# A change to a kernel

A Trainium2 kernel in raw Bass. Each change is traced through the code before it is run; then its result is given, and at the end why.

## The kernel

This version passes the check below. Parts that the changes do not touch are left out, as marked.

~~~python
from contextlib import ExitStack
import concourse.bass as bass
from concourse import mybir
F32 = mybir.dt.float32
F32R = mybir.dt.float32r
ALU = mybir.AluOpType
ACT = mybir.ActivationFunctionType
AX = mybir.AxisListType
P = 128
B = 32
UP, LOW, SELF = range(3)
HI, LO = range(2)
TERMS = [(HI, HI), (LO, HI), (HI, LO)]
NEGMAX, EXPSUM, ADJSUM, DENOM, DIAG, COLS = range(6)
ATTN_EPS = 1e-10
GNN_EPS = 1e-12
OUT_EPS = 1e-5
MOST = 3.4e38
def graph_block(nc: bass.Bass, xT: bass.AP, x: bass.AP, adj: bass.AP, WT: bass.AP, bias: bass.AP,
                gain_cols: bass.AP, shift_cols: bass.AP, gain_row: bass.AP, shift_row: bass.AP, out: bass.AP):
    G, N, D = x.shape
    C = D // P
    assert N == P and D == C * P and G % 4 == 0 and G >= 16
    SCALE = float(D) ** -0.5
    FIRST, LAST = 8, G - 4
    UNROLL = 4
    END = G + 5
    with ExitStack() as ctx:
        def sb(name, shape, dtype=F32):
            return ctx.enter_context(nc.sbuf_tensor(name, shape, dtype))
# ... lines 31 to 34 left out
        w_raw = sb("w_raw", [P, 2, 3, C, D])
        w = sb("w", [P, 2, 3, 2, C, D], F32R)
        bias_all = sb("bias_all", [P, 2, 3, D])
        gain1 = sb("gain1", [P, C])
        shift1 = sb("shift1", [P, C])
        gain2 = sb("gain2", [P, D])
        shift2 = sb("shift2", [P, D])
        ident = sb("ident", [P, P])
        ident_r = sb("ident_r", [P, P], F32R)
        sides = sb("sides", [P, 2, P])
        neg_half = sb("neg_half", [P, 1])
        xt_raw = sb("xt_raw", [P, 2, C, N])
        xn = sb("xn", [P, 2, D])
        adj_tile = [sb("adj_layer1", [P, 2, N]), sb("adj_layer2", [P, 2, N])]
        hT = [sb("hT_layer1", [P, 2, 2, C, N], F32R), sb("hT_layer2", [P, 2, 2, C, N], F32R)]
        cross = [sb(f"cross{k}", [P, N], F32R) for k in (1, 2)]
        U = [sb(f"scores{k}", [P, N]) for k in (1, 2)]
        A = [sb(f"attn{k}", [P, N]) for k in (1, 2)]
        diag_scratch = [sb(f"diag_scratch{k}", [P, N]) for k in (1, 2)]
        AT = [sb(f"attnT{k}", [P, 2, N]) for k in (1, 2)]
        AT_split = [sb(f"attnT_split{k}", [P, 2, 2, N], F32R) for k in (1, 2)]
        A_blocks = sb("attn_blocks", [P, 2, 2, N])
        AT_whole = sb("attnT_whole", [P, 2, N])
        rows_blocks = sb("rows_blocks", [P, D])
        rowsT = sb("rowsT", [P, C, N])
        proj = [sb(f"proj{k}", [P, 3, D]) for k in (1, 2)]
        proj_split = [sb(f"proj_split{k}", [P, 2, 2, D], F32R) for k in (1, 2)]
# ... lines 62 to 72 stand in the diff
        o = sb("o", [P, 2, D])
        p_proj = bank("p_proj", [P, 3, 512])
        p_gather = [bank("p_gather1", [P, 512]), bank("p_gather2", [P, 512])]
        p_score = [bank("p_score1", [P, 4, N]), bank("p_score2", [P, 4, N])]
        E = [p_score[0][:, 2, :], p_score[1][:, 2, :]]
        p_rows = bank("p_rows", [P, 4, N])
        p_attnT = p_rows[:, 3, :]
# ... lines 80 to 86 stand in the diff
        s_const = sem("s_const")
        s_xt = [sem("s_xt_even"), sem("s_xt_odd")]
        s_xn = [sem("s_xn_even"), sem("s_xn_odd")]
        s_adj = [[sem("s_adj1_even"), sem("s_adj1_odd")], [sem("s_adj2_even"), sem("s_adj2_odd")]]
        s_out = [sem("s_out_even"), sem("s_out_odd")]
        s_attn_out = [sem("s_attn_out_even"), sem("s_attn_out_odd")]
        s_attn_in = [sem("s_attn_in_even"), sem("s_attn_in_odd")]
        s_rows_out = [sem("s_rows_out_even"), sem("s_rows_out_odd")]
# ... lines 95 to 103 left out
        s_lo = per_layer("s_lo")
        s_parts = per_layer("s_parts")
        s_score = per_layer("s_score")
        s_cross = per_layer("s_cross")
        s_negmax = per_layer("s_negmax")
        s_exp = per_layer("s_exp")
        s_attn = per_layer("s_attn")
        s_diag = per_layer("s_diag")
        s_denom2 = per_layer("s_denom2")
        s_attn_blocks = per_layer("s_attn_blocks")
        s_attnT = sem("s_attnT")
        s_side = per_layer("s_side")
        s_side_hi = per_layer("s_side_hi")
        s_side_lo = per_layer("s_side_lo")
# ... lines 118 to 122 left out
        s_proj_lo = per_layer("s_proj_lo")
        s_gather = per_layer("s_gather")
        s_whole = per_layer("s_whole")
        s_stats = per_layer("s_stats")
        s_moments = per_layer("s_moments")
        s_veps = per_layer("s_veps")
        s_rstd = per_layer("s_rstd")
        s_nbias = sem("s_nbias")
        s_normed = sem("s_normed")
        s_rows_blocks = sem("s_rows_blocks")
        s_normedT = sem("s_normedT")
        s_relu = sem("s_relu")
        s_scaled = sem("s_scaled")
        s_shifted = sem("s_shifted")
        s_y = sem("s_y")
# ... lines 138 to 143 left out
        def live(i, b):
            return not isinstance(i, int) or 0 <= b < G
        def done(eng, s, b):
            if not isinstance(b, int) or b >= 0:
                eng.wait_ge(s, b + 1)
        def moved(eng, pair, b, slot):
# ... lines 150 to 158 stand in the diff
            first = 0 if live(i, i + 1) and not direct(i, 0, i + 1) else 1
            last = 2 if live(i, i - 3) and not direct(i, 1, i - 3) else 1
            return first, last
        def done_apart(eng, s, b):
            count = b + 1 if isinstance(b, int) else eng.snap(b + 1)
            eng.wait_ge(s_setup, 5)
            eng.wait_ge(s, count)
        def low_projections(op, eng, k, b):
            done(eng, s_proj_hi[k], b)
            op.tensor_tensor(proj_split[k][:, LO], proj[k][:, UP:LOW + 1, :],
# ... lines 169 to 174 stand in the diff
            for i in range(FIRST):
                iteration(i, i % 2)
            with eng.Fori(FIRST, LAST - UNROLL + 1, UNROLL) as i:
                for n in range(UNROLL):
# ... lines 179 to 186 stand in the diff
            for b in (0, 1, 2):
                if b == 2:
                    done(sp, s_lo[0], 0)
                sp.dma_start(xt_raw[:, b % 2], xT[b]).then_inc(s_xt[b % 2], 16)
                if b == 0:
                    for which in range(3):
                        sp.dma_start(w_raw[:, 0, which], WT[0, :, which]).then_inc(s_w[0][which], 16)
                if b < 2:
                    sp.dma_start(adj_tile[0][:, b], adj[b]).then_inc(s_adj[0][b], 16)
                if b == 1:
                    sp.dma_start(bias_all[:, 0], bias[0].partition_broadcast(P)).then_inc(s_bias[0], 16)
                    for which in range(3):
                        sp.dma_start(w_raw[:, 1, which], WT[1, :, which]).then_inc(s_w[1][which], 16)
                    sp.dma_start(bias_all[:, 1], bias[1].partition_broadcast(P)).then_inc(s_bias[1], 16)
                    sp.dma_start(gain1[:], gain_cols).then_inc(s_const, 16)
                    sp.dma_start(shift1[:], shift_cols).then_inc(s_const, 16)
                    sp.dma_start(gain2[:], gain_row.partition_broadcast(P)).then_inc(s_const, 16)
# ... lines 204 to 216 stand in the diff
            def load_attn(i, slot):
# ... lines 218 to 231 stand in the diff
                                 blocks[s][:, first:last]).then_inc(s_attn_in[slot], 16)
# ... lines 233 to 247 stand in the diff
            sp.dma_start(adj_tile[0][:, 0], adj[2]).then_inc(s_adj[0][0], 16)
            def iteration(i, p):
                q = 1 - p
                if live(i, i + 3):
                    done(sp, s_lo[0], i + 1)
                    sp.dma_start(xt_raw[:, q], xT[i + 3]).then_inc(s_xt[q], 16)
                if live(i, i - 1):
                    done(sp, s_attn[1], i - 3)
                    sp.dma_start(adj_tile[1][:, q], adj[i - 1]).then_inc(s_adj[1][q], 16)
                if live(i, i - 1) and not direct_rows(i, i - 1):
                    store_rows(i - 1, q)
                store_attn(i, p)
                if live(i, i - 3):
# ... lines 261 to 267 stand in the diff
                    sp.dma_start(adj_tile[0][:, q], adj[i + 3]).then_inc(s_adj[0][q], 16)
                if live(i, i - 5):
                    done(sp, s_o, i - 5)
                    sp.dma_start(out[i - 5], o[:, q]).then_inc(s_out[q], 16)
            run(sp, iteration)
            moved(sp, s_out, G - 2, 0)
            moved(sp, s_out, G - 1, 1)
        @block.tensor
        def _(pe):
            def score_step(k, slot, n):
                return nc.tensor.matmul(p_score[k][:, HI:LO + 1, :], hT[k][:, slot, HI, n, :],
                                        hT[k][:, slot, HI:LO + 1, n, :], start=(n == 0), stop=(n == C - 1))
            def project_step(k, slot, which, n):
                c, (mv, st) = n // 3, TERMS[n % 3]
                return nc.tensor.matmul(p_proj[:, which, 0:D], hT[k][:, slot, st, c, :],
                                        w[:, k, which, mv, c, :], start=(n == 0), stop=(n == 8))
            def project_and_score(i, k, b, slot, other, b_other, slot_other, b_before, first, last_part,
                                  b_gather=None):
                project, score = live(i, b), live(i, b_other)
                if project:
                    before, b_last = (1 - k, b_before) if live(i, b_before) else (k, b - 1)
                    done(pe, s_biased[before], b_last)
                for n in range(18):
                    if project:
                        if isinstance(b, int) and b == 0 and n % 3 == 0:
                            pe.wait_ge(s_w_lo[k], n // 3 + 1)
                        last = project_step(k, slot, UP + n // 9, n % 9)
                    if score and n == first:
                        done(pe, s_lo[other], b_other)
                        done(pe, s_diag[other], b_other - 1)
                    if score and n >= first and (n - first) % 2 == 0 and (n - first) // 2 < C:
                        step = score_step(other, slot_other, (n - first) // 2)
                        if (n - first) // 2 == C - 1:
                            step.then_inc(s_parts[other], 1)
                    if b_gather is not None and n == 16:
                        gather(k, b_gather)
                    if score and n == last_part:
                        done(pe, s_cross[other], b_other)
                        nc.tensor.matmul(p_score[other][:, HI, :], cross[other][:], ident_r[:], start=False,
                                         stop=True, skip_group_check=True).then_inc(s_score[other], 1)
                if project:
                    last.then_inc(s_proj[k], 1)
                    if direct(i, k, b):
                        done(pe, s_attn[k], b)
                        if k == 1:
                            done(pe, s_lo[1], G - 1)
                        nc.tensor.transpose(p_attnT, A[k][:], ident[:]).then_inc(s_attnT, 1)
                    done(pe, s_self_biased[before], b_last)
                    if isinstance(b, int) and b == 0:
                        pe.wait_ge(s_w_lo[k], 3 * C)
                    for n in range(9):
                        last = project_step(k, slot, SELF, n)
                    last.then_inc(s_self[k], 1)
# ... lines 321 to 330 stand in the diff
            pe.wait_ge(s_setup, 5)
            pe.wait_ge(s_ident_r, 1)
            pe.wait_ge(s_ident_p, 2)
# ... lines 334 to 354 stand in the diff
        @block.vector
        def _(dve):
            def row_moments(k, b, slot):
                done(dve, s_self_biased[k], b)
# ... lines 359 to 398 stand in the diff
                nc.vector.bn_aggr(moments[:, 2], stats6[:, 2]).then_inc(s_y_moments, 1)
                done(dve, s_y_moments, b)
                nc.vector.tensor_scalar(veps[:, 2:3], moments[:, 2, 1:2], OUT_EPS, None, ALU.add)
                nc.vector.tensor_scalar(neg_mean[:, 2:3], moments[:, 2, 0:1], -1.0, None,
                                        ALU.mult).then_inc(s_y_veps, 1)
            def low_rows(b, slot):
                done(dve, s_hi[1], b)
                nc.vector.tensor_tensor(hT[1][:, slot, LO], relu_T, hT[1][:, slot, HI].bitcast(F32),
                                        ALU.subtract).then_inc(s_lo[1], 1)
            def add_bias(k, b, sides_too):
                if isinstance(b, int) and b == 0:
                    dve.wait_ge(s_bias[k], 16)
                if sides_too:
                    done(dve, s_proj[k], b)
                    nc.vector.tensor_tensor(proj[k][:, UP:LOW + 1, :], p_proj[:, UP:LOW + 1, 0:D],
                                            bias_all[:, k, UP:LOW + 1, :], ALU.add).then_inc(s_biased[k], 1)
                else:
                    done(dve, s_self[k], b)
                    nc.vector.tensor_tensor(proj[k][:, SELF, :], p_proj[:, SELF, 0:D],
                                            bias_all[:, k, SELF, :], ALU.add).then_inc(s_self_biased[k], 1)
# ... lines 419 to 442 stand in the diff
                dve.wait_ge(s_w_hi[k][which], 1)
                nc.vector.tensor_tensor(w[:, k, which, LO], w_raw[:, k, which],
                                        w[:, k, which, HI].bitcast(F32), ALU.subtract).then_inc(s_w_lo[k], C)
            dve.wait_ge(s_setup, 5)
            nc.vector.tensor_copy(ident_r[:], ident[:]).then_inc(s_ident_r, 1)
            for k in range(2):
                nc.vector.tensor_copy(ident_p[k], ident[:]).then_inc(s_ident_p, 1)
            dve.wait_ge(s_ident_p, 2)
            dve.wait_ge(s_w[0][UP], 16)
            for c in range(C):
                nc.vector.tensor_copy(w[:, 0, UP, HI, c], w_raw[:, 0, UP, c]).then_inc(s_w_hi[0][UP], 1)
                dve.wait_ge(s_w_hi[0][UP], c + 1)
                nc.vector.tensor_tensor(w[:, 0, UP, LO, c], w_raw[:, 0, UP, c],
                                        w[:, 0, UP, HI, c].bitcast(F32), ALU.subtract).then_inc(s_w_lo[0], 1)
            low_weights(0, LOW)
            done(dve, s_score[0], 0)
            scaled_scores(0, 0, 0)
            low_weights(0, SELF)
            mask(0, 0, 0, 0)
# ... lines 462 to 520 stand in the diff
            def cross_scores(k, b):
                done(act, s_parts[k], b)
# ... lines 523 to 530 stand in the diff
                nc.scalar.activation(AT_split[k][:, HI], AT[k][:], ACT.Copy).then_inc(s_side_hi[k], 1)
            def high_projections(k, b):
                done(act, s_biased[k], b)
                nc.scalar.activation(proj_split[k][:, HI], proj[k][:, UP:LOW + 1, :],
                                     ACT.Copy).then_inc(s_proj_hi[k], 1)
            def normalise(which, rows_in, rows_out, s_rows):
                nc.scalar.activation(rows_out, rows_in, ACT.Identity, bias=nbias[:, which:which + 1],
                                     scale=rstd[:, which:which + 1]).then_inc(s_rows, 1)
            def relu_rows(i, b, slot):
                if isinstance(i, int) and b == 0:
                    act.wait_ge(s_const, 64)
                done(act, s_lo[1], b - 1)
                if direct_rows(i, b):
                    done(act, s_normedT, 0)
                    rows_in = relu_T
                else:
                    act.wait_ge(s_rows_in[slot], (b - slot) * 32 + 64)
                    rows_in = rowsT[:]
                for c in range(C):
# ... lines 550 to 562 stand in the diff
                normalise(2, y[:], o[:, q, :], s_o)
            def high_input(b, slot):
                moved(act, s_xt, b, slot)
                done(act, s_self[0], b - 2)
                nc.scalar.activation(hT[0][:, slot, HI], xt_raw[:, slot], ACT.Copy).then_inc(s_hi[0], 1)
            def high_weights(k, which):
                act.wait_ge(s_w[k][which], 16)
                nc.scalar.activation(w[:, k, which, HI], w_raw[:, k, which],
                                     ACT.Copy).then_inc(s_w_hi[k][which], 1)
            high_input(0, 0)
            cross_scores(0, 0)
            high_weights(0, LOW)
            high_weights(0, SELF)
            exponentials(0, 0, 0)
            squared_denominators(0, 0, 0)
            def iteration(i, p):
                q = 1 - p
                if isinstance(i, int) and i == 0:
# ... lines 581 to 588 stand in the diff
                    done(act, s_nbias, i - 1)
# ... lines 590 to 618 stand in the diff
        def _(pool):
            def cut_sides(k, b):
                nc.gpsimd.tensor_tensor(AT[k][:], AT_whole[:, k].unsqueeze(1).broadcast_to([P, 2, N]), sides[:],
                                        ALU.mult).then_inc(s_side[k], 1)
            def low_sides(k, b):
                done(pool, s_side_hi[k], b)
                nc.gpsimd.tensor_tensor(AT_split[k][:, LO], AT[k][:], AT_split[k][:, HI].bitcast(F32),
                                        ALU.subtract).then_inc(s_side_lo[k], 1)
            def reciprocal_root(which):
                return nc.gpsimd.tensor_tensor(rstd[:, which:which + 1], veps[:, which:which + 1], neg_half[:],
                                               ALU.pow)
            def negative_bias(which):
                return nc.gpsimd.tensor_tensor(nbias[:, which:which + 1], neg_mean[:, which:which + 1],
                                               rstd[:, which:which + 1], ALU.mult)
            def deviation_layer1(b):
                done(pool, s_veps[0], b)
# ... lines 635 to 637 left out
            def deviation_layer2(b):
                done(pool, s_veps[1], b)
# ... lines 640 to 645 left out
            def low_input(b, slot):
                done(pool, s_hi[0], b)
                nc.gpsimd.tensor_tensor(hT[0][:, slot, LO], xt_raw[:, slot], hT[0][:, slot, HI].bitcast(F32),
                                        ALU.subtract).then_inc(s_lo[0], 1)
            nc.gpsimd.memset(ident[:], 0.0).then_inc(s_setup, 1)
# ... lines 651 to 653 left out
            nc.gpsimd.affine_select(out=ident[:], in_=ident[:], compare_op=ALU.not_equal, fill=1.0, base=0,
                                    pattern=[[-1, P]], channel_multiplier=1).then_inc(s_setup, 1)
            nc.gpsimd.affine_select(out=sides[:, UP, :], in_=sides[:, UP, :], compare_op=ALU.is_gt, fill=0.0,
                                    base=0, pattern=[[-1, P]], channel_multiplier=1).then_inc(s_setup, 1)
            nc.gpsimd.affine_select(out=sides[:, LOW, :], in_=sides[:, LOW, :], compare_op=ALU.is_gt,
# ... lines 659 to 662 left out
            def iteration(i, p):
                q = 1 - p
                if isinstance(i, int) and i == 0:
                    low_input(1, 1)
                if live(i, i - 4) and not by_vector(i, 1, i - 4):
                    low_projections(nc.gpsimd, pool, 1, i - 4)
                if attn_layers(i - 1)[0] < attn_layers(i - 1)[1]:
                    pool.wait_ge(s_attn_in[q], attn_moves(i - 1, q) * 4)
# ... lines 671 to 689 left out
def kernel(x, adj, L0_gnn_Wl, L0_gnn_bl, L0_gnn_Ws, L0_gnn_bs, L0_gnn_Wr, L0_gnn_br, L0_gnn_ln_w, L0_gnn_ln_b):
# ... lines 691 to 693 left out
    G, N, D = x.shape
    C = D // P
# ... lines 696 to 716 left out
~~~

## The check

Each version is built for the chip and then run in the instruction-level simulator with its race detector on. The run must end, and the outputs must be finite and agree with the reference within bounds. A version can fail by a data race, a semaphore race, a deadlock, NaN or inf, wrong values, a read of memory that it has not written, or a refusal by the build. The simulator fills memory that was never written with NaN and refuses most reads of bytes that still belong to an earlier tile.

## Change 1, to the kernel above

~~~diff
--- before.py
+++ after.py
@@ -62,11 +62,11 @@
         gathered = sb("gathered", [P, D])
         normed = sb("normed", [P, D])
         stats6 = sb("stats6", [P, 3, 6])
-        rows = [sb(f"rows{k}", [P, 2, COLS]) for k in (1, 2)]
+        rows = [sb(f"rows{k}", [P, 4, COLS]) for k in (1, 2)]
         y = sb("y", [P, D])
         moments = sb("moments", [P, 3, 2])
         neg_mean = sb("neg_mean", [P, 3])
-        eps_units = [sb(f"eps_units{k}", [P, 2]) for k in (1, 2)]
+        eps_units = [sb(f"eps_units{k}", [P, 4]) for k in (1, 2)]
         veps = sb("veps", [P, 3])
         rstd = sb("rstd", [P, 3])
         nbias = sb("nbias", [P, 3])
@@ -80,7 +80,10 @@
         ident_p = [p_score[0][:, 3, :], p_score[1][:, 3, :]]
         attn_mem = [nc.dram_tensor(f"attn_mem_{slot}", (P, 2, N), F32, kind="Internal").ap() for slot in range(2)]
         rows_mem = [nc.dram_tensor(f"rows_mem_{slot}", (P, D), F32, kind="Internal").ap() for slot in range(2)]
-        ctx_rows = [gathered[:], p_gather[1][:, 0:D]]
+        def home(k, b):
+            return p_gather[0] if k == 0 or isinstance(b, int) and b == G - 1 else p_gather[1]
+        def ctx_rows(k, b):
+            return gathered[:] if k == 0 else home(k, b)[:, 0:D]
         relu_T = p_rows[:, 0:C, :]
         s_w = [[sem(f"s_w{k}_{name}") for name in ("up", "low", "self")] for k in (1, 2)]
         s_bias = [sem("s_bias1"), sem("s_bias2")]
@@ -150,9 +153,9 @@
             if not isinstance(b, int) or b >= 0:
                 eng.wait_ge(pair[slot], (b - slot) * 8 + 16)
         def attn_moves(i, slot):
-            return (i - slot) * 8 + 16
+            return (i - slot) * 8 + (16 if slot == 1 else 0)
         def direct(i, k, b):
-            return isinstance(i, int) and (b == 0 if k == 0 else G - 2 <= b < G)
+            return isinstance(i, int) and (0 <= b < 2 if k == 0 else G - 2 <= b < G)
         def direct_rows(i, b):
             return isinstance(i, int) and b == G - 1
         def attn_layers(i):
@@ -169,6 +172,8 @@
                              proj_split[k][:, HI].bitcast(F32), ALU.subtract).then_inc(s_proj_lo[k], 1)
         def last_graph(i):
             return isinstance(i, int) and i == G + 2
+        def draining(i):
+            return isinstance(i, int) and i >= G
         def by_vector(i, k, b):
             return isinstance(i, int) and (0 <= b < 2 if k == 0 else G - 2 <= b < G)
         def run(eng, iteration):
@@ -179,8 +184,13 @@
                     iteration(i + n, n % 2)
             for i in range(LAST, END):
                 iteration(i, i % 2)
-        def col(tile, slot, k):
-            return tile[:, slot, k:k + 1]
+        def row_slot(k, b, slot):
+            return slot + 2 if k == 1 and isinstance(b, int) and b >= G - 2 else slot
+        def col(k, b, slot, which):
+            return rows[k][:, row_slot(k, b, slot), which:which + 1]
+        def units(k, b, slot):
+            slot = row_slot(k, b, slot)
+            return eps_units[k][:, slot:slot + 1]
         block = ctx.enter_context(nc.Block())
         @block.sync
         def _(sp):
@@ -204,13 +214,10 @@
                     sp.dma_start(shift2[:], shift_row.partition_broadcast(P)).then_inc(s_const, 16)
             def store_attn(i, slot):
                 first, last = attn_layers(i)
-                blocks1, blocks2 = i + 1, i - 2
-                if not isinstance(i, int):
-                    blocks1, blocks2 = sp.snap(blocks1), sp.snap(blocks2)
                 if first == 0:
-                    sp.wait_ge(s_attn_blocks[0], blocks1)
-                if last == 2:
-                    sp.wait_ge(s_attn_blocks[1], blocks2)
+                    sp.wait_ge(s_attn_blocks[0], i)
+                elif last == 2:
+                    sp.wait_ge(s_attn_blocks[1], i - 2)
                 if first < last:
                     sp.dma_start(attn_mem[slot][:, first:last], A_blocks[:, slot, first:last]).then_inc(
                         s_attn_out[slot], 16)
@@ -218,14 +225,7 @@
                 first, last = attn_layers(i)
                 if first == last:
                     return
-                moves, cut1, cut2 = attn_moves(i, slot), i + 1, i - 3
-                if not isinstance(i, int):
-                    moves, cut1, cut2 = sp.snap(moves), sp.snap(cut1), sp.snap(cut2)
-                sp.wait_ge(s_attn_out[slot], moves)
-                if first == 0:
-                    sp.wait_ge(s_side[0], cut1)
-                if last == 2 and (not isinstance(i, int) or i >= 4):
-                    sp.wait_ge(s_side[1], cut2)
+                sp.wait_ge(s_attn_out[slot], attn_moves(i, slot))
                 blocks = attn_mem[slot].rearrange("(r a) k (s b) -> s a k r b", a=B, b=B)
                 for s in range(4):
                     sp.dma_start(AT_whole[s * B:(s + 1) * B, first:last, :].rearrange("a k (r b) -> a k r b", b=B),
@@ -233,15 +233,12 @@
             def store_rows(b, slot):
                 done(sp, s_rows_blocks, b)
                 sp.dma_start(rows_mem[slot], rows_blocks[:]).then_inc(s_rows_out[slot], 16)
-            def load_rows(b, slot):
-                moves, read = (b - slot) * 8 + 16, b
-                if not isinstance(b, int):
-                    moves, read = sp.snap(moves), sp.snap(read)
-                sp.wait_ge(s_rows_out[slot], moves)
-                if not isinstance(b, int) or b >= 1:
-                    sp.wait_ge(s_relu, read)
+            def load_rows(i, b, slot):
+                sp.wait_ge(s_rows_out[slot], (b - slot) * 8 + 16)
                 blocks = rows_mem[slot].rearrange("(r a) (c s b) -> s a c r b", a=B, b=B, c=C)
                 for s in range(4):
+                    if s == 3 and live(i, i):
+                        sp.wait_ge(s_side[0], i + 1)
                     sp.dma_start(rowsT[s * B:(s + 1) * B, :, :].rearrange("a c (r b) -> a c r b", b=B),
                                  blocks[s]).then_inc(s_rows_in[slot], 16)
             done(sp, s_diag[0], 0)
@@ -261,7 +258,9 @@
                     done(sp, s_y, i - 5)
                     sp.dma_start(xn[:, q], x[i - 3]).then_inc(s_xn[q], 16)
                 if live(i, i - 1) and not direct_rows(i, i - 1):
-                    load_rows(i - 1, q)
+                    load_rows(i, i - 1, q)
+                if draining(i) and live(i, i - 4):
+                    done(sp, s_side[1], i - 4)
                 load_attn(i, p)
                 if live(i, i + 3):
                     done(sp, s_attn[0], i + 1)
@@ -321,10 +320,15 @@
             def gather(k, b):
                 done(pe, s_side_lo[k], b)
                 done(pe, s_proj_lo[k], b)
-                done(pe, s_whole[0] if k == 0 else s_y, b - 1)
+                if k == 0:
+                    done(pe, s_whole[0], b - 1)
+                elif isinstance(b, int) and b == G - 1:
+                    done(pe, s_whole[0], b)
+                else:
+                    done(pe, s_y, b - 1)
                 for side in (UP, LOW):
                     for n, (mv, st) in enumerate(TERMS):
-                        last = nc.tensor.matmul(p_gather[k][:, 0:D], AT_split[k][:, st, side, :],
+                        last = nc.tensor.matmul(home(k, b)[:, 0:D], AT_split[k][:, st, side, :],
                                                 proj_split[k][:, mv, side, :],
                                                 start=(side == UP and n == 0), stop=(side == LOW and n == 2))
                 last.then_inc(s_gather[k], 1)
@@ -334,21 +338,29 @@
             project_and_score(-1, 1, -4, 1, 0, 0, 0, -1, 0, 14)
             def iteration(i, p):
                 q = 1 - p
-                if last_graph(i):
-                    project_and_score(i, 1, i - 3, q, 1, G, 0, i, 0, 14, i - 4)
+                if isinstance(i, int) and i == 0:
+                    project_and_score(0, 0, 0, 0, 0, G, 0, -4, 0, 14)
+                    project_and_score(0, 1, -3, 1, 0, 1, 1, 0, 0, 14)
+                    gather(0, 0)
                     return
-                late = isinstance(i, int) and (i == 0 or i >= G)
-                first, last_part = (10, 17) if late else (0, 14)
-                project_and_score(i, 0, i, p, 0, i + 1, q, i - 4, first, last_part)
+                if draining(i):
+                    if last_graph(i):
+                        project_and_score(i, 1, i - 3, q, 1, G, 0, i, 0, 14, i - 4)
+                        return
+                    project_and_score(i, 1, i - 3, q, 1, i - 2, p, i, 10, 17)
+                    if live(i, i - 1):
+                        done(pe, s_normed, i - 1)
+                        done(pe, s_lo[1], i - 2)
+                        for c in range(C):
+                            last = nc.tensor.transpose(relu_T[:, c, :], normed[:, c * P:(c + 1) * P], ident[:])
+                        last.then_inc(s_normedT, 1)
+                    if live(i, i - 4):
+                        gather(1, i - 4)
+                    return
+                project_and_score(i, 0, i, p, 0, i + 1, q, i - 4, 0, 14)
                 if live(i, i - 4):
                     gather(1, i - 4)
-                project_and_score(i, 1, i - 3, q, 1, i - 2, p, i, first, last_part)
-                if live(i, i - 1) and direct_rows(i, i - 1):
-                    done(pe, s_normed, i - 1)
-                    done(pe, s_lo[1], i - 2)
-                    for c in range(C):
-                        last = nc.tensor.transpose(relu_T[:, c, :], normed[:, c * P:(c + 1) * P], ident[:])
-                    last.then_inc(s_normedT, 1)
+                project_and_score(i, 1, i - 3, q, 1, i - 2, p, i, 0, 14)
                 if live(i, i):
                     gather(0, i)
             run(pe, iteration)
@@ -359,40 +371,41 @@
                 done(dve, s_diag[k], b)
                 done(dve, s_gather[k], b)
                 nc.vector.scalar_tensor_tensor(
-                    out=ctx_rows[k], in0=proj[k][:, SELF, :], scalar=col(rows[k], slot, DIAG),
-                    in1=p_gather[k][:, 0:D], op0=ALU.mult, op1=ALU.add).then_inc(s_whole[k], 1)
+                    out=ctx_rows(k, b), in0=proj[k][:, SELF, :], scalar=col(k, b, slot, DIAG),
+                    in1=home(k, b)[:, 0:D], op0=ALU.mult, op1=ALU.add).then_inc(s_whole[k], 1)
                 done(dve, s_whole[k], b)
-                nc.vector.bn_stats(stats6[:, k], ctx_rows[k]).then_inc(s_stats[k], 1)
+                nc.vector.bn_stats(stats6[:, k], ctx_rows(k, b)).then_inc(s_stats[k], 1)
                 done_apart(dve, s_stats[k], b)
                 nc.vector.bn_aggr(moments[:, k], stats6[:, k]).then_inc(s_moments[k], 1)
             def row_variance(k, b, slot):
                 done(dve, s_moments[k], b)
                 done(dve, s_denom2[k], b)
-                return nc.vector.tensor_scalar(veps[:, k:k + 1], eps_units[k][:, slot:slot + 1], GNN_EPS,
+                return nc.vector.tensor_scalar(veps[:, k:k + 1], units(k, b, slot), GNN_EPS,
                                                moments[:, k, 1:2], ALU.mult, ALU.add)
             def normalise_layer1(i, q):
                 row_moments(0, i - 1, q)
                 row_variance(0, i - 1, q)
                 nc.vector.tensor_scalar(neg_mean[:, 0:1], moments[:, 0, 0:1], -1.0, None,
                                         ALU.mult).then_inc(s_veps[0], 1)
-            def centre_layer2(i):
+            def centre_layer2(i, b):
                 if isinstance(i, int) and i == 4:
                     dve.wait_ge(s_const, 64)
-                nc.vector.scalar_tensor_tensor(out=ctx_rows[1], in0=ctx_rows[1], scalar=moments[:, 1, 0:1],
+                nc.vector.scalar_tensor_tensor(out=ctx_rows(1, b), in0=ctx_rows(1, b), scalar=moments[:, 1, 0:1],
                                                in1=gain2[:], op0=ALU.subtract,
                                                op1=ALU.mult).then_inc(s_scaled, 1)
             def output_rows(i, p):
                 b = i - 4
                 done(dve, s_rstd[1], b)
                 done(dve, s_scaled, b)
-                nc.vector.scalar_tensor_tensor(out=ctx_rows[1], in0=ctx_rows[1], scalar=rstd[:, 1:2],
+                nc.vector.scalar_tensor_tensor(out=ctx_rows(1, b), in0=ctx_rows(1, b), scalar=rstd[:, 1:2],
                                                in1=shift2[:], op0=ALU.mult, op1=ALU.add).then_inc(s_shifted, 1)
                 done(dve, s_shifted, b)
                 moved(dve, s_xn, b, p)
                 done(dve, s_o, b - 1)
-                nc.vector.scalar_tensor_tensor(out=y[:], in0=ctx_rows[1], scalar=0.0,
+                nc.vector.scalar_tensor_tensor(out=y[:], in0=ctx_rows(1, b), scalar=0.0,
                                                in1=xn[:, p, :], op0=ALU.max,
                                                op1=ALU.add).then_inc(s_y, 1)
+            def output_moments(b):
                 done(dve, s_y, b)
                 nc.vector.bn_stats(stats6[:, 2], y[:]).then_inc(s_y_stats, 1)
                 done_apart(dve, s_y_stats, b)
@@ -419,24 +432,25 @@
             def scaled_scores(k, b, slot):
                 nc.vector.tensor_tensor_reduce(U[k][:], p_score[k][:, HI, :], cross[k][:].bitcast(F32), -SCALE,
                                                MOST, ALU.add, ALU.min,
-                                               col(rows[k], slot, NEGMAX)).then_inc(s_negmax[k], 1)
+                                               col(k, b, slot, NEGMAX)).then_inc(s_negmax[k], 1)
             def mask(i, k, b, slot):
                 done(dve, s_exp[k], b)
                 moved(dve, s_adj[k], b, slot)
                 nc.vector.tensor_tensor_reduce(A[k][:], E[k], adj_tile[k][:, slot, :], 1.0, 0.0, ALU.mult,
-                                               ALU.add, col(rows[k], slot, ADJSUM)).then_inc(s_attn[k], 1)
+                                               ALU.add, col(k, b, slot, ADJSUM)).then_inc(s_attn[k], 1)
                 done(dve, s_attn[k], b)
                 if not direct(i, k, b):
                     nc.vector.transpose(A_blocks[:, 1 - slot, k], A[k][:]).then_inc(s_attn_blocks[k], 1)
             def diagonal(k, b, slot):
                 done(dve, s_attn[k], b)
                 nc.vector.tensor_tensor_reduce(diag_scratch[k][:], A[k][:], ident_p[k], 1.0, 0.0, ALU.mult,
-                                               ALU.add, col(rows[k], slot, DIAG)).then_inc(s_diag[k], 1)
+                                               ALU.add, col(k, b, slot, DIAG)).then_inc(s_diag[k], 1)
             def block_rows(b):
                 done(dve, s_normed, b)
                 nc.vector.transpose(rows_blocks[:], normed[:]).then_inc(s_rows_blocks, 1)
             def cut_sides(k, b):
-                done(dve, s_attnT, 0 if k == 0 else b - G + 3)
+                done(dve, s_side_lo[k], b - 1)
+                done(dve, s_attnT, b if k == 0 else b - G + 4)
                 nc.vector.tensor_tensor(AT[k][:], p_attnT.unsqueeze(1).broadcast_to([P, 2, N]), sides[:],
                                         ALU.mult).then_inc(s_side[k], 1)
             def low_weights(k, which):
@@ -462,59 +476,86 @@
             diagonal(0, 0, 0)
             def iteration(i, p):
                 q = 1 - p
+                if draining(i):
+                    drain(i, p, q)
+                    return
                 if live(i, i - 1):
                     normalise_layer1(i, q)
                 if live(i, i - 2):
                     low_rows(i - 2, p)
                 if live(i, i - 3):
                     mask(i, 1, i - 3, q)
+                if isinstance(i, int) and i == 0:
+                    add_bias(0, 0, True)
+                    cut_sides(0, 0)
+                    add_bias(0, 0, False)
+                    low_projections(nc.vector, dve, 0, 0)
                 if live(i, i + 1):
                     done(dve, s_score[0], i + 1)
                 if live(i, i - 3):
                     diagonal(1, i - 3, q)
                 if live(i, i + 1):
                     scaled_scores(0, i + 1, q)
-                if live(i, i):
+                if not isinstance(i, int) or i > 0:
                     add_bias(0, i, True)
-                if live(i, i) and direct(i, 0, i):
-                    cut_sides(0, i)
-                if live(i, i - 1) and not direct_rows(i, i - 1):
+                if isinstance(i, int) and i == 1:
+                    cut_sides(0, 1)
+                if live(i, i - 1):
                     block_rows(i - 1)
                 if live(i, i + 1):
                     mask(i, 0, i + 1, q)
                     diagonal(0, i + 1, q)
-                if live(i, i):
+                if not isinstance(i, int) or i > 0:
                     add_bias(0, i, False)
-                if by_vector(i, 0, i):
-                    low_projections(nc.vector, dve, 0, i)
                 if isinstance(i, int) and i == 1:
-                    low_weights(1, LOW)
-                if last_graph(i):
-                    add_bias(1, i - 3, True)
-                    cut_sides(1, i - 3)
+                    low_projections(nc.vector, dve, 0, 1)
                 if live(i, i - 4):
                     row_moments(1, i - 4, p)
-                if last_graph(i):
+                    row_variance(1, i - 4, p).then_inc(s_veps[1], 1)
+                    centre_layer2(i, i - 4)
+                    output_rows(i, p)
+                if live(i, i - 2):
+                    done(dve, s_score[1], i - 2)
+                if live(i, i - 3):
+                    add_bias(1, i - 3, True)
+                if live(i, i - 2):
+                    scaled_scores(1, i - 2, p)
+                if live(i, i - 4):
+                    output_moments(i - 4)
+                if live(i, i - 3):
+                    add_bias(1, i - 3, False)
+                if isinstance(i, int) and i in (1, 2):
+                    for which in (UP, LOW) if i == 1 else (SELF,):
+                        low_weights(1, which)
+            def drain(i, p, q):
+                if live(i, i - 1):
+                    normalise_layer1(i, q)
+                if live(i, i - 2):
+                    low_rows(i - 2, p)
+                if i == G:
+                    mask(i, 1, i - 3, q)
+                    diagonal(1, i - 3, q)
+                if live(i, i - 3):
+                    done(dve, s_proj_lo[1], i - 4)
+                    add_bias(1, i - 3, True)
+                    if direct(i, 1, i - 3):
+                        cut_sides(1, i - 3)
+                if live(i, i - 2):
+                    done(dve, s_score[1], i - 2)
+                    scaled_scores(1, i - 2, p)
+                    mask(i, 1, i - 2, p)
+                    diagonal(1, i - 2, p)
+                if by_vector(i, 1, i - 3):
                     low_projections(nc.vector, dve, 1, i - 3)
+                if live(i, i - 4):
+                    row_moments(1, i - 4, p)
+                if live(i, i - 3):
                     add_bias(1, i - 3, False)
                 if live(i, i - 4):
                     row_variance(1, i - 4, p).then_inc(s_veps[1], 1)
-                    centre_layer2(i)
+                    centre_layer2(i, i - 4)
                     output_rows(i, p)
-                if live(i, i - 2):
-                    done(dve, s_score[1], i - 2)
-                if live(i, i - 3) and not last_graph(i):
-                    add_bias(1, i - 3, True)
-                if live(i, i - 2):
-                    scaled_scores(1, i - 2, p)
-                if live(i, i - 3) and not last_graph(i):
-                    if direct(i, 1, i - 3):
-                        cut_sides(1, i - 3)
-                    add_bias(1, i - 3, False)
-                    if by_vector(i, 1, i - 3):
-                        low_projections(nc.vector, dve, 1, i - 3)
-                if isinstance(i, int) and i < 2:
-                    low_weights(1, UP if i == 0 else SELF)
+                    output_moments(i - 4)
             run(dve, iteration)
         @block.scalar
         def _(act):
@@ -523,8 +564,8 @@
                 nc.scalar.activation(cross[k][:], p_score[k][:, LO, :], ACT.Copy).then_inc(s_cross[k], 1)
             def exponentials(k, b, slot):
                 done(act, s_negmax[k], b)
-                nc.scalar.activation(E[k], U[k][:], ACT.Exp, bias=col(rows[k], slot, NEGMAX),
-                                     scale=-1.0, accum_out=col(rows[k], slot, EXPSUM)).then_inc(s_exp[k], 1)
+                nc.scalar.activation(E[k], U[k][:], ACT.Exp, bias=col(k, b, slot, NEGMAX),
+                                     scale=-1.0, accum_out=col(k, b, slot, EXPSUM)).then_inc(s_exp[k], 1)
             def high_sides(k, b):
                 done(act, s_side[k], b)
                 done(act, s_gather[k], b - 1)
@@ -550,13 +591,14 @@
                     last = nc.scalar.activation(relu_T[:, c, :], rows_in[:, c, :], ACT.Relu,
                                                 bias=shift1[:, c:c + 1], scale=gain1[:, c:c + 1])
                 last.then_inc(s_relu, 1)
+            def high_rows(b, slot):
                 done(act, s_relu, b)
                 done(act, s_self[1], b - 2)
                 nc.scalar.activation(hT[1][:, slot, HI], relu_T, ACT.Copy).then_inc(s_hi[1], 1)
             def squared_denominators(k, b, slot):
                 done(act, s_attn[k], b)
-                nc.scalar.activation(eps_units[k][:, slot:slot + 1], col(rows[k], slot, EXPSUM), ACT.Square,
-                                     bias=col(rows[k], slot, ADJSUM), scale=ATTN_EPS).then_inc(s_denom2[k], 1)
+                nc.scalar.activation(units(k, b, slot), col(k, b, slot, EXPSUM), ACT.Square,
+                                     bias=col(k, b, slot, ADJSUM), scale=ATTN_EPS).then_inc(s_denom2[k], 1)
             def finish(i, q):
                 moved(act, s_out, i - 7, q)
                 done(act, s_y_nbias, i - 5)
@@ -581,8 +623,10 @@
                     high_input(1, 1)
                 if live(i, i - 2):
                     relu_rows(i, i - 2, p)
-                if live(i, i + 1):
+                if live(i, i + 1) and not (isinstance(i, int) and i == 0):
                     cross_scores(0, i + 1)
+                if live(i, i - 2):
+                    high_rows(i - 2, p)
                 if live(i, i - 4):
                     high_sides(1, i - 4)
                 if live(i, i - 1):
@@ -590,29 +634,39 @@
                     if not direct_rows(i, i - 1):
                         done(act, s_rows_blocks, i - 2)
                     normalise(0, gathered[:], normed[:], s_normed)
+                if isinstance(i, int) and i == 0:
+                    high_sides(0, 0)
+                    high_projections(0, 0)
+                    cross_scores(0, 1)
                 if live(i, i + 1):
                     exponentials(0, i + 1, q)
-                if live(i, i):
+                if live(i, i) and not (isinstance(i, int) and i == 0):
                     high_sides(0, i)
                     high_projections(0, i)
                 if live(i, i + 2):
                     high_input(i + 2, p)
                 if live(i, i + 1):
                     squared_denominators(0, i + 1, q)
-                if live(i, i - 3):
+                if live(i, i - 3) and (not draining(i) or i == G):
                     squared_denominators(1, i - 3, q)
-                if live(i, i - 5):
+                if live(i, i - 5) and not draining(i):
                     finish(i, q)
                 if live(i, i - 2):
                     cross_scores(1, i - 2)
                 if live(i, i - 3):
+                    if draining(i):
+                        done(act, s_gather[1], i - 4)
                     high_projections(1, i - 3)
                 if live(i, i - 2):
                     exponentials(1, i - 2, p)
-                if isinstance(i, int) and i == 0:
+                if draining(i) and live(i, i - 2):
+                    squared_denominators(1, i - 2, p)
+                if live(i, i - 5) and draining(i):
+                    finish(i, q)
+                if isinstance(i, int) and i == 1:
                     high_weights(1, UP)
                     high_weights(1, LOW)
-                if isinstance(i, int) and i == 1:
+                if isinstance(i, int) and i == 2:
                     high_weights(1, SELF)
             run(act, iteration)
         @block.gpsimd
~~~

### Trace

**Step 1, the hunks in order.**
1. `rows` and `eps_units` grow to four slots.
2. `ctx_rows` becomes a function; `home` puts layer 2 of graph G-1 in `p_gather[0]`.
3. `attn_moves` is shifted by one move on slot 0, and `direct` covers layer-1 graphs 0 and 1.
4. `draining`, `row_slot` and `units` are added, and `col` is changed.
5. `store_attn`, `load_attn` and `load_rows` lose waits. `load_rows` gains one on `s_side[0]`, and draining iterations gain one on `s_side[1]`.
6. PE: `gather` gets a new wait, iterations 0 and >= G are reordered.
7. DVE: the steady order changes, `output_moments` is split off, `drain` is new, and `cut_sides` gains a wait.
8. ACT: `high_rows` is split off, iteration 0 is reordered, drain waits are added, and layer-2 weights move one trip later.

**Step 2, do the attention counts still match?** At i=0 graph 1 is now direct, so `attn_layers(0)` is (1,1) and nothing is stored. The first store is i=1, slot 1: `attn_moves` gives 0+16 = 16. For i=2, slot 0, it gives 16; i=3 gives 32; i=4 gives 32. Each is the number of stores made on that slot times 16. Pool waits four times that, and four loads of 16 supply it. `s_attn_blocks[0]` counts graphs 2, 3, ..., so graph i+1 is number i, as written. Graph i-3 of layer 2 is number i-2, as written. The last store is at i=G (graph G-3); G-2 and G-1 are direct.

**Step 3, the `elif` in `store_attn`.** With both layers stored, only layer 1's count is waited. In DVE `iteration`, `mask(i, 1, i - 3, q)` comes before `mask(i, 0, i + 1, q)`, and the Trainium skill states that VectorE is strict FIFO. The later transpose's increment covers the earlier one.

**Step 4, who protects `AT_whole` and `rowsT`?** `load_attn(i)` overwrites what `cut_sides(0, i)` and `cut_sides(1, i-4)` read. The wait `sp.wait_ge(s_side[0], i + 1)` stands before it on SP, for i from 1 to G-1. It covers layer 1. Layer 2 is covered if Pool cuts layer 2 first in its iteration; those Pool lines are left out. At i=G, `done(sp, s_side[1], i - 4)` covers layer 2 openly.
For `rowsT`, the load of graph i-1 follows `s_rows_out`, hence `block_rows(i-1)`, hence ACT's `normalise` in iteration i, which ACT issues after `relu_rows(i, i - 2)`. The dropped `s_relu` wait is implied. For `attn_mem`, the store at i follows the previous trip's `s_side[0] >= i`, which implies that load i-2 landed.

**Step 5, the bank `p_rows` at the start.** `p_attnT` shares it with `relu_T`. PE transposes graph 1 at i=1 after `s_attn[0] >= 2`, and that mask follows `cut_sides(0, 0)` on DVE. ACT first writes `relu_T` at i=2, after `s_rows_in[0] >= 64`. The fourth quarter of that load waits `s_side[0] >= 2`, so DVE has finished reading graph 1's transpose. No collision remains.

**Step 6, iteration 0, can it lock?** PE projects graph 0, waits `s_attn[0] >= 1` (DVE prologue), transposes, projects SELF. DVE does `add_bias`, `cut_sides`, `add_bias` False and `low_projections`; the last needs ACT's `high_projections(0, 0)`, which needs only `s_biased`. ACT then does `cross_scores(0, 1)`, whose parts come from PE's second call, which waits `s_lo[0] >= 2` and `s_diag[0] >= 1`. DVE then waits for `s_score[0]`. Each wait looks back, and gather(0,0) follows. At i=1 and 2 the layer-2 weights are made before PE first uses them at i=3: 6 then 9 counts, matching `3 * C`.

**Step 7, steady trip.** DVE runs `row_moments(1, i-4)` before `add_bias(1, i-3, True)`, so gather i-4, and with it the old `proj[1]` reads, is over. `output_rows` waits `s_o` for i-5; ACT's `finish(i, q)` precedes `cross_scores(1, i - 2)` and needs only `s_y_nbias` of the previous trip, produced by `output_moments`. ACT's `high_rows` after `cross_scores(0, i + 1)` depends on `s_relu` and `s_self[1]` of i-4, both earlier. This closes without a cycle.

**Step 8, drain at i=G.** PE takes `before` = (1, G-4), since graph G is not live; that was the last user of `p_proj`. At n=10 it waits `s_lo[1] >= G-1` and `s_diag[1] >= G-2`, both issued on DVE before `add_bias`. DVE's wait `s_proj_lo[1]` for G-4 is Pool's first act in iteration G. ACT's `high_projections(1, G-3)` waits gather G-4, which PE issues at the end of iteration G after `s_y` of G-5 (DVE, G-1). DVE's `mask(i, 1, G-2)` waits for that ACT chain, but PE's gather needs nothing later from DVE.

**Step 9, i=G+1 and G+2.** At G+1, `low_rows(G-1)` follows ACT's in-place `relu_T`, which follows PE's `s_normedT` of iteration G. PE's transpose waits `s_lo[1] >= G` before touching `p_rows`. `cut_sides(1, G-2)` waits `s_side_lo[1]` for G-3 and `s_attnT >= 3`; G-1 waits 4; the counts are 1, 2 for layer 1 and 3, 4 here. `A[1]` is rewritten by `mask(G-1)` only after that cut. At G+2, gather(1, G-2) at n=16 needs `s_y` of G-3, done at G+1, and ACT's high side comes before its wait on that gather. At G+3 gather(1, G-1) remains.

**Step 10, `home` and the extra slots.** Gather(1, G-1) into `p_gather[0]` waits `s_whole[0] >= G`, the last layer-1 read of it. DVE may meanwhile read `p_gather[1]`, another bank. For DIAG, `diagonal(1, G-2)` at i=G precedes `row_moments(1, G-4)`; `row_slot` gives 2 against 0, so no value is lost. Writers and readers all go through `col` and `units`.

**Step 11, semaphores with two incrementing engines.** `s_side[1]` passes from Pool to DVE at G-2, behind `s_side_lo[1]` of G-3. `s_proj_lo[1]` passes behind `done(dve, s_proj_lo[1], i - 4)`. `s_side[0]` passes from DVE to Pool at graph 2, behind load 1, which waited for 2. These three are ordered.

**Step 12, weighing.** No fault was found in the printed lines. The riskiest new access is the overwrite of `AT_whole[:, 1]` with its own wait gone; `sp.wait_ge(s_side[0], i + 1)` closes it, given Pool's unseen order. The forecast is a pass.

Verdict before the run: it passes the check (chance of passing: 82 in 100).

### Result

The version passed the check. It also gave the right result on a Trainium2 chip.

## Why change 1 passed

A near version failed with a data race:

~~~text
RaceCondition: Single-core race (core 0)
READ(rows2) without proper synchronization with prior op WRITE(rows2) which is DVE instruction #4564, but this READ is only synchronized with DVE instructions through #4563.
Prior Instruction I-3152 : DVE TENSOR_TENSOR_REDUCE wait:S[s_attn2]>=127 out=[dt.float32@diag_scratch2_set:[[128, 128], [1, 128]], dt.float32@rows2_set+4:[[10, 128], [1, 1]]] in=[dt.float32@attn2_set:[[128, 128], [1, 128]], dt.float32@p_score2_set+384:[[512, 128], [1, 128]], 0, 1] isa_opcode=174 verify=True op_name=TENSOR_TENSOR_REDUCE rd1_en=True subdim=0 shape=CustomDveShape.TTSS imm2=0.0 row=2 perf_max=0 stateful=False 
[cut]
~~~

From that version to this one (the hunks that bear on the fault; 4 others are left out):

~~~diff
--- before.py
+++ after.py
@@ -63,9 +63,9 @@
         normed = sb("normed", [P, D])
         stats6 = sb("stats6", [P, 3, 6])
-        rows = [sb(f"rows{k}", [P, 2, COLS]) for k in (1, 2)]
+        rows = [sb(f"rows{k}", [P, 4, COLS]) for k in (1, 2)]
         y = sb("y", [P, D])
         moments = sb("moments", [P, 3, 2])
         neg_mean = sb("neg_mean", [P, 3])
-        eps_units = [sb(f"eps_units{k}", [P, 2]) for k in (1, 2)]
+        eps_units = [sb(f"eps_units{k}", [P, 4]) for k in (1, 2)]
         veps = sb("veps", [P, 3])
         rstd = sb("rstd", [P, 3])
@@ -185,6 +185,11 @@
             for i in range(LAST, END):
                 iteration(i, i % 2)
-        def col(tile, slot, k):
-            return tile[:, slot, k:k + 1]
+        def row_slot(k, b, slot):
+            return slot + 2 if k == 1 and isinstance(b, int) and b >= G - 2 else slot
+        def col(k, b, slot, which):
+            return rows[k][:, row_slot(k, b, slot), which:which + 1]
+        def units(k, b, slot):
+            slot = row_slot(k, b, slot)
+            return eps_units[k][:, slot:slot + 1]
         block = ctx.enter_context(nc.Block())
         @block.sync
@@ -366,5 +372,5 @@
                 done(dve, s_gather[k], b)
                 nc.vector.scalar_tensor_tensor(
-                    out=ctx_rows(k, b), in0=proj[k][:, SELF, :], scalar=col(rows[k], slot, DIAG),
+                    out=ctx_rows(k, b), in0=proj[k][:, SELF, :], scalar=col(k, b, slot, DIAG),
                     in1=home(k, b)[:, 0:D], op0=ALU.mult, op1=ALU.add).then_inc(s_whole[k], 1)
                 done(dve, s_whole[k], b)
@@ -375,5 +381,5 @@
                 done(dve, s_moments[k], b)
                 done(dve, s_denom2[k], b)
-                return nc.vector.tensor_scalar(veps[:, k:k + 1], eps_units[k][:, slot:slot + 1], GNN_EPS,
+                return nc.vector.tensor_scalar(veps[:, k:k + 1], units(k, b, slot), GNN_EPS,
                                                moments[:, k, 1:2], ALU.mult, ALU.add)
             def normalise_layer1(i, q):
@@ -439,9 +445,10 @@
                 done(dve, s_attn[k], b)
                 nc.vector.tensor_tensor_reduce(diag_scratch[k][:], A[k][:], ident_p[k], 1.0, 0.0, ALU.mult,
-                                               ALU.add, col(rows[k], slot, DIAG)).then_inc(s_diag[k], 1)
+                                               ALU.add, col(k, b, slot, DIAG)).then_inc(s_diag[k], 1)
             def block_rows(b):
                 done(dve, s_normed, b)
                 nc.vector.transpose(rows_blocks[:], normed[:]).then_inc(s_rows_blocks, 1)
             def cut_sides(k, b):
+                done(dve, s_side_lo[k], b - 1)
                 done(dve, s_attnT, b if k == 0 else b - G + 4)
                 nc.vector.tensor_tensor(AT[k][:], p_attnT.unsqueeze(1).broadcast_to([P, 2, N]), sides[:],
@@ -591,6 +598,6 @@
             def squared_denominators(k, b, slot):
                 done(act, s_attn[k], b)
-                nc.scalar.activation(eps_units[k][:, slot:slot + 1], col(rows[k], slot, EXPSUM), ACT.Square,
-                                     bias=col(rows[k], slot, ADJSUM), scale=ATTN_EPS).then_inc(s_denom2[k], 1)
+                nc.scalar.activation(units(k, b, slot), col(k, b, slot, EXPSUM), ACT.Square,
+                                     bias=col(k, b, slot, ADJSUM), scale=ATTN_EPS).then_inc(s_denom2[k], 1)
             def finish(i, q):
                 moved(act, s_out, i - 7, q)
~~~

It could most easily have broken at `i == G` in `drain`, where `diagonal(1, i - 2, p)` stands before `row_moments(1, i - 4, p)`. Graphs G-2 and G-4 have the same parity, hence the same `slot`. `row_slot` keeps them apart: it returns `slot + 2` for layer-2 graphs G-2 and G-1, so G-2 writes row 2 while G-4 is still read from row 0.

The near version had `rows` of two slots. Its message names a write to `rows2_set+4`, with row length 10: slot 0, column DIAG. Its `S[s_attn2]>=127` makes it graph 126, which is G-2 if G is 128 (G is not printed), so instruction #4564 is that `diagonal`. The unnamed reader is likely `row_moments(1, G - 4, 0)` through `col(rows[k], slot, DIAG)`. Its `done(dve, s_diag[k], b)` asks for 125, not 127, so #4564 is not covered. Had the order been supplied, it would have read the wrong graph's diagonal (not run). `units` does the same for `squared_denominators(1, i - 2, p)` against `row_variance(1, i - 4, p)`.

Rule: the VectorE page says same-engine order does not make a read after a write safe, and the race detector enforces it; the slot overlap itself comes from the code.

The trace in hindsight. The forecast was right. Step 10 decided it: "`row_slot` gives 2 against 0" is exactly what the near version lacked, though the trace gave it one line, ranked `AT_whole` as riskier and did not name `eps_units` of G-4.

Step 7 is false in "`s_y_nbias` of the previous trip, produced by `output_moments`": the printed `output_moments` ends in `.then_inc(s_y_veps, 1)`, and its increments are `s_y_stats`, `s_y_moments` and `s_y_veps`. The increment of `s_y_nbias` is not printed. The words "needs only" in that step are false as well: `finish` first waits in `moved(act, s_out, i - 7, q)`, which also looks back.

Recounted and true: moves 16, 16, 32, 32; `s_attnT` 3 and 4; `s_lo[1] >= G`.

Step 4 rested on Pool's order in left-out lines, as it said; the pass settles that for this run, as it does the hand-overs in step 11.

To carry over. When a drain moves a later graph's writes ahead of an earlier graph's reads, check every per-graph row indexed by parity for two live graphs in one slot, the small scalar rows as well as the large buffers. A reader's wait on its own graph's count does not cover a newer write, even on the same VectorE queue.
